# A change to a kernel

A Trainium2 kernel in raw Bass. Each change is traced through the code before it is run; then its result is given, and at the end why.

## The inputs

From the reference program:

~~~python
kernel_name = 'mk_conv_preact_d2_conv_nhwc256_r4_504b0c'
~~~

The reference program's inputs, by name, type and shape:

~~~text
x: float32 [32, 32, 32, 64]
L0_conv_q: float32 [2, 16]
L0_conv_Wk: float32 [64, 32]
L0_conv_Wv: float32 [64, 32]
L0_conv_Wmlp: float32 [32, 4]
L0_conv_alpha: float32 []
L0_conv_We: float32 [4, 3, 3, 64, 64]
L0_conv_be: float32 [4, 64]
L1_conv_Wr: float32 [64, 16]
L1_conv_br: float32 [16]
L1_conv_gamma: float32 [16]
L1_conv_beta: float32 [16]
L1_conv_mean: float32 [16]
L1_conv_var: float32 [16]
L1_conv_Ws: float32 [16, 144]
L1_conv_bs: float32 [144]
L1_conv_Wi: float32 [64, 64]
L1_conv_bi: float32 [64]
~~~

## The kernel

This version passes the check below. Parts that the changes do not touch are left out, as marked.

~~~python
from contextlib import ExitStack
import numpy as np
import concourse.bass as bass
from concourse import mybir
F32 = mybir.dt.float32
F32R = mybir.dt.float32r
BF16 = mybir.dt.bfloat16
ALU = mybir.AluOpType
ACT = mybir.ActivationFunctionType
AX = mybir.AxisListType
B, H, W, C = 32, 32, 32, 64
S = H * W
NP = B // 2
GP = NP // 2
QP = GP // 2
HW = S // 2
PW = W + 2
PS = PW * PW
K = 4
HEADS, DH = 2, 16
D = HEADS * DH
STEPS = 3
PHASES = 2 * STEPS
QUADS = PHASES * QP
LAST = PHASES - 2
TEMP = 1.5
TAPS = 9
# ... lines 28 to 35 left out
T = S // 128
CH = 4
BF16_ONE = 0x3F80
def att_uses():
    uses = [(0, ("gn", 0)), (0, ("scores", 0)), (1, ("values", 0)), (0, ("logits", 0))]
    def attention_map(q):
        return [(0, ("map", q, 0)), (1, ("map", q, 1))]
    uses += attention_map(0)
    uses += [(0, ("permute", 0))] + [(1, ("turn", 13)), (1, ("turn", 14)), (1, ("turn", 15)), (0, ("gn", 2))]
    uses += attention_map(1) + [(1, ("gn", 3))] + attention_map(2) + attention_map(3) + [(0, ("scores", 1)), (1, ("values", 1))]
    uses += [(0, ("logits", 1))] + attention_map(4)
    for p in range(1, PHASES - 1):
        if p == 1:
            uses += [(0, ("permute", 1))]
        uses += [(0, ("scores", p + 1)), (1, ("values", p + 1))] + attention_map(QP * p + 1)
        uses += [(0, ("logits", p + 1))] + attention_map(QP * p + 2) + attention_map(QP * p + 3)
        uses += [(0, ("permute", p + 1))] + attention_map(QP * p + 4)
    for j in range(1, QP):
# ... lines 54 to 60 stand in the diff
ROW = 3 * C
ROW_AT = (1, 0, 2)
class Use:
    def __init__(self, *key):
        at = [k for _, k in ATT_USES].index(key)
        self.unit = ATT_USES[at][0]
        self.before = sum(u == self.unit for u, _ in ATT_USES[:at])
# ... lines 68 to 70 left out
        self.eng, self.sem, self.base, self.n = eng, sem, 0, 0
# ... lines 72 to 81 left out
CUT = H // 2 + 1
SMALL = (4 + K) * D + 29 + K
# ... lines 84 to 89 left out
def chunk(c):
    return slice(c, GP, 2) if c < 2 else slice(CH * c, CH * c + CH)
ORDER = (0, 5, 1, 6, 2, 7, 3, 8, 4)
# ... lines 93 to 95 left out
def build(nc, A, out):
    ctx = ExitStack()
    with ctx:
        def sb(name, shape, dt=F32):
            return ctx.enter_context(nc.sbuf_tensor(name, shape, dt))
        def sem(name):
            return ctx.enter_context(nc.semaphore(name))
        xin = sb("xin", [128, NP, S])
        x = sb("x", [128, NP, S])
        experts = sb("experts", [128, K, 4 * ROW])
        comb = sb("comb", [128, 2, 2, 4 * ROW])
        xpad = sb("xpad", [128, 4, PW, PW])
# ... lines 108 to 110 left out
        sum_sel = cmp[:, :, :, :, :].rearrange("p a i e j -> p (a i e j)")[:, 0:(TAPS + 1) * 32].rearrange("p (t c) -> p t c", c=32)
        wse = sb("wse", [RR, TAPS, 128], F32R)
        row_sums = sb("row_sums", [128, 2, 2, H // 2, PW])
# ... lines 114 to 132 left out
        small = sb("small", [128, SMALL])
        wide = sb("wide", [128, 2 * 128 + 2 * C])
        def packed(tile, first, n):
            return tile[:, first:first + n]
# ... lines 137 to 139 left out
        be_s, earlier, rpar, below, alpha, bi_s = (
            packed(small, (4 + K) * D + first, n) for first, n in ((0, K), (K, K * K), (20, 5), (25, 2), (27, 1), (28, 1)))
        earlier = earlier.rearrange("p (a b) -> p a b", a=K)
# ... lines 143 to 151 left out
        stats = sb("stats", [128, NP, 2, 6])
# ... lines 153 to 168 left out
        stage = x[:, 0:3, :].rearrange("p a b -> p (a b)")
# ... lines 170 to 173 left out
        conv = ctx.enter_context(nc.psum_tensor("conv", [128, 2, S], F32))
        att = ctx.enter_context(nc.psum_tensor("att", [128, 2, S], F32))
# ... lines 176 to 216 left out
        comb_added = [sem("comb_added_a"), sem("comb_added_b")]
        conv_full = sem("conv_full")
        conv_emptied = sem("conv_emptied")
# ... lines 220 to 227 left out
        sums_ready = sem("sums_ready")
        differences_ready = sem("differences_ready")
        middle_full = sem("middle_full")
        middle_copied = sem("middle_copied")
        middle_read = sem("middle_read")
        scale_ready = sem("scale_ready")
        rounded = sem("rounded")
        reduced = sem("reduced")
        short_emptied = sem("short_emptied")
        edge_cleared = sem("edge_cleared")
# ... lines 238 to 243 stand in the diff
        misc_full = sem("misc_full")
        misc_free = sem("misc_free")
        xn_ready = sem("xn_ready")
        xi_ready = sem("xi_ready")
        r_ready = sem("r_ready")
        rhi_ready = sem("rhi_ready")
        rhi_copied = [sem("rhi_copied0"), sem("rhi_copied1")]
# ... lines 251 to 271 left out
        def sum_of(n, h):
            first = 64 * (n ^ h)
            return slice(first, first + 64), slice(n * HW, (n + 1) * HW)
        def img(ap):
            return ap.rearrange("p (a b) -> p a b", a=H)
        def inner(q, n):
            return xpad[:, 2 * (q % 2) + n, 1:H + 1, 1:W + 1]
        own = (slice(0, 64), slice(64, 128))
        def halves():
            return ((h, slice(h * HW, (h + 1) * HW)) for h in range(2))
        def slot(q, n):
            return (q // QP % 2) * GP + q % QP + QP * n
        def sections(q, h):
            return 2 * q + h + 1
        def final_parts(q, h):
            return 2 * (sections(q, h) - 2 * QP * LAST - 2 * sum(s < q for s in SHORT_FINAL))
# ... lines 288 to 299 stand in the diff
            return slice(first, first + C)
# ... lines 301 to 306 stand in the diff
            return sum(hurried(k) for k in range(q + 1))
        def added(q):
            return (K - 1) * (2 + min(q, GATHER_FROM - 1) + 1) + max(0, q - GATHER_FROM + 1)
        def modulated(eng, q):
            for n in range(2):
                use = Use("map", q, n)
                eng.wait_ge(att_free[use.unit], use.freed)
        CONSTS = [
            (experts[:, :, 0:TAPS * C], A["We"].rearrange("p (k t) -> p k t", k=K)),
# ... lines 316 to 326 left out
        def _(eng):
# ... lines 328 to 333 left out
            eng.dma_start(wide[:, :], A["c_wide"]).then_inc(wide_in, 16)
# ... lines 335 to 341 left out
            for n in range(GP):
                eng.wait_ge(turn_full, FIRST.index(n) + 1)
                load_pair(GP + n, n)
            def write_forms():
                eng.wait_ge(forms_ready, 4)
                table = forms[:, :, :].rearrange("k p c -> p k c")
                eng.dma_start(table[:, :, 4 * ROW:7 * ROW], experts[0:C, :, 0:3 * ROW]).then_inc(forms_out, 16)
                eng.dma_start(table[:, :, ROW:4 * ROW], experts[0:C, :, ROW:4 * ROW]).then_inc(forms_out, 16)
                eng.dma_start(table[:, :, 0:ROW], minus_forms[0:C, :, :]).then_inc(forms_out, 16)
            def chosen_of(q):
                p, j = divmod(q, QP)
# ... lines 353 to 356 left out
            def gather(q):
                at = iter(chosen_of(q))
                first, size = (0, 4 * ROW) if q in SHORT else (4 * ROW, TAPS * C)
                for n in range(2):
                    if q == GATHER_FROM:
                        for m in range(2):
                            eng.wait_ge(comb_added[m], added(q - 1))
                    else:
                        eng.wait_ge(comb_added[n], added(q - 1))
                    for m in range(2):
                        for r in range(TOP):
                            eng.dma_start(chosen[own[m], n, r, 0:size],
                                          forms[bass.ds(next(at), 1), :, first:first + size].rearrange("k p c -> (k p) c")).then_inc(gathered[n], 16)
# ... lines 370 to 373 left out
            eng.wait_ge(residual_added, residuals(QP * LAST + 2))
# ... lines 375 to 400 left out
        def _(eng):
# ... lines 402 to 404 left out
            def turn(k):
# ... lines 406 to 418 left out
                for t in range(T):
                    if k < GP:
                        for m in range(2):
                            last = nc.tensor.matmul(unit[own[m], 128 * t:128 * t + 128], ximg[k][:, m, t, :], ident[:, :],
                                                    start=True, stop=True)
                    else:
                        last = nc.tensor.transpose(unit[:, 128 * t:128 * t + 128], xpix[k % GP][:, t, :], ident[:, :])
                last.then_inc(full, 1)
            def group_average(c, pairs, n, averaged, value):
                if c == 1:
                    to, full = conv[:, 1, HW:HW + 2 * n], second_averaged
                    eng.wait_ge(turn_emptied, GP)
                else:
                    use = Use("gn", c)
                    claim(use)
                    to, full = att[:, use.unit, 0:2 * n], att_full[use.unit]
                eng.wait_ge(averaged, value)
                nc.tensor.matmul(to, pair_avg[:, :], mv[:, pairs, :], start=True, stop=True).then_inc(full, 1)
            def attend(p, name, weights):
# ... lines 438 to 445 left out
                for h, cols in halves():
                    for n in range(2):
                        if p > 1 and h == 1 and n == 1:
                            emptied(eng, QP * (p - 1) - 1, 1)
                        for i in range(QP):
                            last = nc.tensor.matmul(att[32 * i:32 * i + 32, use.unit, cols], weights[:, n, :],
                                                    x[:, (p % 2) * GP + 2 * i + n, cols], start=(n == 0), stop=(n == 1))
                last.then_inc(att_full[use.unit], 1)
            def first_attend(n):
# ... lines 455 to 459 left out
                for use, weights in zip(uses, (sw_first, uw_first)):
                    for h, cols in halves():
                        for i in range(QP):
                            last = nc.tensor.matmul(att[32 * i:32 * i + 32, use.unit, cols], weights[:, 2 * i + n, :],
                                                    xin[:, 2 * i + n, cols], start=(n == 0), stop=(n == 1))
                    if n == 1:
                        last.then_inc(att_full[use.unit], 1)
                if n == 1:
                    eng.wait_ge(nmr_ready, 2)
                    eng.wait_ge(turn_emptied, GP)
                    for m in range(2):
                        for i in range(QP):
                            last = nc.tensor.matmul(conv[32 * i:32 * i + 32, 1, 2 * HW - 1:2 * HW], uw[:, m, :],
                                                    nmr[:, 2 * i + m:2 * i + m + 1], start=(m == 0), stop=(m == 1))
                    last.then_inc(shift_full, 1)
            def first_map():
# ... lines 476 to 479 left out
                for h, cols in halves():
                    for m in range(2):
                        for n in range(2):
                            last = nc.tensor.matmul(att[own[m], uses[n].unit, cols], first_sel[own[n], m, :],
                                                    attn[own[n], cols], start=True, stop=True)
                            if h == 1 and m == 1:
                                last.then_inc(att_full[uses[n].unit], 1)
            def logits(p):
                use = Use("logits", p)
                claim(use)
                eng.wait_ge(gated_ready, p + 1)
                nc.tensor.matmul(att[:, use.unit, 0:GP * K], same_image[:, :], zt[:, :],
                                 start=True, stop=True).then_inc(att_full[use.unit], 1)
            def attention_map(q):
                uses = [Use("map", q, n) for n in range(2)]
                for use in uses:
                    claim(use)
                eng.wait_ge(parts_ready, q // QP + 1)
                for h, cols in halves():
                    for m in range(2):
                        for n in range(2):
                            last = nc.tensor.matmul(att[own[m], uses[n].unit, cols], map_sel[own[n], q % QP, m, :],
                                                    parts[own[n], cols], start=True, stop=True)
                            if h == 1 and m == 1:
                                last.then_inc(att_full[uses[n].unit], 1)
            def permute(p):
# ... lines 506 to 508 left out
                for n, rows, to in ((0, 0, 0), (1, 0, 1), (1, 1, 0), (0, 1, 1)):
                    last = nc.tensor.matmul(att[own[to], use.unit, HW * rows:HW * rows + QP * K],
                                            ident[own[rows], own[rows]],
                                            pack[own[rows], p % 2, QP * n:QP * n + QP, :], start=True, stop=True)
                last.then_inc(att_full[use.unit], 1)
            def project(k, s, m):
# ... lines 515 to 517 left out
                for h, cols in halves():
                    last = nc.tensor.matmul(att[own[h], 1, cols], wr[:, :], xn[s][:, cols], start=True, stop=True)
                last.then_inc(misc_full, 1)
            def project_xi(k, s, m):
# ... lines 522 to 524 left out
                for n in range(2):
                    for h, cols in halves():
                        rows, bank = sum_of(n, h)
                        for upper in range(2):
                            last = nc.tensor.matmul(att[rows.start + 32 * upper:rows.start + 32 * upper + 32, 1, bank],
                                                    wi[own[n], 64 * n + 32 * upper:64 * n + 32 * upper + 32],
                                                    xn[s][own[n], cols], start=True, stop=True)
                last.then_inc(misc_full, 1)
            def beside(p, j, h, t):
# ... lines 534 to 557 left out
                elif p < PHASES - 1:
# ... lines 559 to 563 left out
                    elif at == (0, 1, 2):
                        attention_map(q + 1)
                    elif at == (1, 0, 1):
                        logits(p + 1)
                    elif at in ((1, 0, 5), (2, 0, 3), (3, 1, 2)):
                        attention_map(q + 1)
                    elif at == (3, 0, 5):
                        permute(p + 1)
                else:
                    if at == (1, 0, 3):
                        attention_map(q + 1)
                    elif at == (3, 0, 6):
                        eng.wait_ge(att_free[1], sum(u == 1 for u, _ in ATT_USES))
                        project(0, 0, 0)
                    elif at == (3, 1, 2):
                        project_xi(0, 0, 1)
            def beside_short(p, j, at):
                q = QP * p + j
                if j == 0 and at == (0, 0):
                    if p == 1:
                        permute(1)
                    if p < PHASES - 1:
                        attend(p + 1, "scores", sw)
                        attend(p + 1, "values", uw)
                elif at == ((1, 0) if j == 0 else (0, 1)):
                    attention_map(q + 1)
                elif p == PHASES - 1 and j == 2 and at == (3, 0):
                    group_average(4, slice(0, GP), GP, late_mv_ready, GP)
            def convolve_short(p, j):
                q, w = QP * p + j, SHORT.index(QP * p + j)
                odd = [xpad[:, 2 * (q % 2) + n, 1:H + 1:2, :] for n in range(2)]
                even = [xpad[:, 2 * (q % 2) + n, 0:H:2, :] for n in range(2)]
                stages = ((0, 3, [row_sums[:, 0, n, :, :] for n in range(2)]), (1, 0, [row_sums[:, 1, n, :, :] for n in range(2)]),
                          (0, 1, even), (1, 2, odd))
                for n in range(2):
                    eng.wait_ge(comb_added[n], added(q))
                for m, (h, form, rows_in) in enumerate(stages):
                    if m < 2:
                        emptied(eng, q - 1, h)
                        eng.wait_ge(sums_ready, 2 * w + m + 1)
                        if m and q < GATHER_FROM:
                            eng.wait_ge(minus_ready, 2 * (w + 1))
                    else:
                        eng.wait_ge(differences_ready, 2 * w + m - 1)
                        eng.wait_ge(middle_read if h else middle_copied, 2 * (w + 1))
                    for kw in range(3):
                        for n, rows, to in ((0, 0, 0), (1, 0, 1), (1, 1, 0), (0, 1, 1)):
                            last = nc.tensor.matmul(
                                conv[own[to], h, HW * rows:HW * rows + HW],
                                comb[own[rows], q % 2, n, form * ROW + kw * C:form * ROW + kw * C + C],
                                rows_in[n][own[rows], :, kw:kw + W], start=(kw == 0), stop=(kw == 2))
                        if kw == 2:
# ... lines 616 to 621 stand in the diff
                if before > 0:
                    emptied(eng, q - 1, h)
                if q == 0 and h == 1:
                    eng.wait_ge(turn_emptied, EARLY)
                if q - 2 in SHORT and h == 0:
                    eng.wait_ge(edge_cleared, SHORT.index(q - 2) + 1)
                if q == 0 and h == 0:
                    eng.wait_ge(first_rows, 2)
                elif q == 0 or h == 0:
                    modulated(eng, q)
                    for n in range(2):
                        eng.wait_ge(comb_added[n], added(q))
                for t in range(TAPS):
                    kh, kw = divmod(t, 3)
                    if q == 0 and h == 0 and kw == 0:
                        for n in range(2):
                            eng.wait_ge(comb_added[n], (K - 1) * (kh + 1))
                    for n, rows, to in ((0, 0, 0), (1, 0, 1), (1, 1, 0), (0, 1, 1)):
                        last = nc.tensor.matmul(
                            conv[own[to], h, HW * rows:HW * rows + HW], comb[own[rows], q % 2, n, tap(t)],
                            xpad[own[rows], 2 * (q % 2) + n, kh + 16 * h:kh + 16 * h + 16, kw:kw + W],
                            start=(t == 0), stop=(t == TAPS - 1))
                    if t == TAPS - 1:
                        last.then_inc(conv_full, 1)
# ... lines 646 to 656 left out
            turn(8)
            first_attend(1)
            turn(9)
            logits(0)
            first_map()
            for k in range(GP + 2, EARLY):
                turn(k)
# ... lines 664 to 669 stand in the diff
                    for h in range(2):
                        convolve(p, j, h)
            eng.wait_ge(final_emptied, FINAL_PARTS - 2)
            for n in range(2):
                eng.wait_ge(att_free[n], sum(u == n for u, _ in ATT_USES))
            def turn_back(k, m):
                eng.wait_ge(misc_free, m)
                eng.wait_ge(fin_ready, k + 1)
                cols = fin.rearrange("c (p t) -> c t p", t=T)
                for t in range(T):
                    last = nc.tensor.transpose(att[:, 1, 128 * t:128 * t + 128], cols[:, t, :], ident[:, :])
                last.then_inc(misc_full, 1)
            def expand(k, s, i):
                e = k * TAPS + i
                unit = (s * TAPS + i) % 2
# ... lines 685 to 687 left out
                for h, cols in halves():
                    if not (isinstance(k, int) and k == 0 and i < 2):
                        eng.wait_ge(prod_ready, 2 * (e - 2) + h + 1)
                    nc.tensor.matmul(conv[:, unit, cols], wse[:, ORDER[i], :], rstk[s][0:RR, cols],
                                     start=True, stop=True).then_inc(exp_full, 1)
            def add_up(k, r):
                if r == 0 and k > 0:
                    eng.wait_ge(sum_emptied, PARTS_OF_SUM * k)
                eng.wait_ge(prod_ready, 2 * (k * TAPS + ROUNDS[r][-1] + 1))
                for i in ROUNDS[r]:
                    t = ORDER[i]
                    for n in range(2):
                        for h, cols in halves():
                            rows, bank = sum_of(n, h)
                            own_rows = slice(64 * n, 64 * n + 64)
                            for upper in (range(2) if t == TAPS // 2 else [int(t > TAPS // 2)]):
                                q = slice(rows.start + 32 * upper, rows.start + 32 * upper + 32)
                                last = nc.tensor.matmul(att[q, 0, bank], sum_sel[own_rows, t + upper, :],
                                                        prod[i][own_rows, cols], start=(r == 0), stop=(r == len(ROUNDS) - 1))
                last.then_inc(sum_done, 1)
            def involve(k, s, first=False, last=False):
# ... lines 709 to 718 left out
                if not last:
# ... lines 720 to 752 left out
        def _(eng):
            eng.dma_start(ident[:, :], A["c_ident"]).then_inc(turn_consts_in, 16)
            eng.dma_start(small[:, :], A["c_small"]).then_inc(soon_consts_in, 16)
# ... lines 756 to 787 left out
            def begin_combine(q):
                p, j = divmod(q, QP)
                if q >= 2:
                    eng.wait_ge(conv_full, sections(q - 2, 1))
                if j == 0 and p < 2:
                    eng.wait_ge(route_step, ROUTE_STEPS * p + WSEL_STEP)
                elif j == 0:
# ... lines 795 to 797 left out
                if q in SHORT:
                    if q < GATHER_FROM:
                        eng.wait_ge(forms_ready, 3)
                    taps = [slice(0, 4 * ROW)]
                elif q == 0:
                    taps = [slice(ROW_AT[kh] * ROW, (ROW_AT[kh] + 1) * ROW) for kh in range(3)]
                else:
                    taps = [slice(0, TAPS * C)]
                for cols in taps:
                    for n in range(int(hurried(q)), 2):
                        if q >= GATHER_FROM:
                            eng.wait_ge(gathered[n], 64 * (q - GATHER_FROM + 1))
                            first, weight = chosen[:, n, 0, cols], top_weight[:, p % 2, j + QP * n, 0:1]
                        else:
                            first, weight = experts[:, 0, cols], wsel[:, p % 2, j + QP * n, 0:1]
                        nc.scalar.activation(comb[:, q % 2, n, cols], first, ACT.Identity, scale=weight).then_inc(comb_begun[n], 1)
            def empty_conv(q, h):
                p, j = divmod(q, QP)
                eng.wait_ge(conv_full, sections(q, h))
                if j == 0 and h == 0:
                    eng.wait_ge(bias_ready, p + 1)
                for n in range(2):
                    nc.scalar.activation(x[:, slot(q, n), h * HW:(h + 1) * HW], conv[:, h, n * HW:(n + 1) * HW],
                                         ACT.Identity, bias=bias[:, p % 2, n, j:j + 1]).then_inc(conv_emptied, 1)
            def copy_middle(q):
                p, j = divmod(q, QP)
                if j == 0:
                    eng.wait_ge(bias_ready, p + 1)
                if q >= QP * (PHASES - 1):
# ... lines 827 to 834 stand in the diff
                    eng.wait_ge(scale_ready, p)
                    nc.scalar.activation(attn[:, :], attn[:, :], ACT.Copy, scale=soft[:, 6:7]).then_inc(attn_ready, 1)
                    eng.wait_ge(attn_ready, p + 1)
                    for m in range(2):
                        use = Use("map", QP * p - 1, m)
                        eng.wait_ge(att_full[use.unit], use.full)
                else:
                    eng.wait_ge(reduced, 2 * (p - 1) + n)
                nc.scalar.activation(parts[:, :], attn[:, :], ACT.Copy).then_inc(parts_ready if n == 2 else rounded, 1)
            def late_stats(q, n):
                k, before = slot(q, n), 2 * (q - QP * LAST) + n
                if q in SHORT:
# ... lines 847 to 849 left out
                part = stats[:, k, 0, 0:1]
# ... lines 851 to 856 left out
            def expanded_weights():
                late = Steps(eng, late_setup)
                eng.wait_ge(late_consts_in, 16 * len(LATE_CONSTS))
                late.then(nc.scalar.activation(
                    st_exp.rearrange("p (g j t) -> p g j t", g=G16, j=C // G16),
                    st_ws.rearrange("p (g t) -> p g t", g=G16).unsqueeze(2).to_broadcast([RR, G16, C // G16, TAPS]), ACT.Copy))
                for n in range(2):
                    late.then(nc.scalar.activation(st_bd[:, :, 64 * n:64 * n + 64], st_exp.rearrange("p (t c) -> p t c", t=TAPS),
# ... lines 865 to 902 left out
            for p in range(1, PHASES):
                for j in range(QP):
# ... lines 905 to 907 left out
                    if p < PHASES - 1 and j == 0:
                        exponentials(p + 1)
                    if q in SHORT:
                        copy_middle(q)
                    if p < PHASES - 1 and j == 1:
                        route_exp(p + 1)
                    if p < PHASES - 1 and j == 2:
                        round_attention(p + 1, 0)
# ... lines 916 to 923 stand in the diff
                            late_stats(q - 2, n)
                    if q == QP * (PHASES - 1) + 1:
                        expanded_weights()
            eng.wait_ge(nmr_ready, 5)
            eng.wait_ge(pads_zeroed, 4)
            def normalise2(k, s):
                nc.scalar.activation(xn[s], xin[:, k, :], ACT.Identity, bias=nmr[:, bass.ds(k, 1)],
                                     scale=rstd[:, bass.ds(k, 1)]).then_inc(xn_ready, 1)
            def empty_xi(s, m):
                eng.wait_ge(misc_full, m + 1)
                for n in range(2):
                    for h in range(2):
                        rows, bank = sum_of(n, h)
                        done = nc.scalar.activation(
                            xip[s][own[n], 1 + 16 * h:17 + 16 * h, 1:W + 1],
                            att[rows, 1, bank].rearrange("p (a b) -> p a b", b=W), ACT.Identity, bias=bi_s[rows, 0:1])
                done.then_inc(misc_free, 1)
            def empty_r(k, s, m):
# ... lines 942 to 944 left out
                for h, cols in halves():
                    done = nc.scalar.activation(r64[:, cols], att[own[h], 1, cols], ACT.Relu, bias=rsc[own[h], 3:4],
                                                scale=rsc[own[h], 1:2])
# ... lines 948 to 950 left out
            def empty_sum(k):
                eng.wait_ge(sum_done, len(ROUNDS) * (k + 1))
                for n in range(2):
                    for h, cols in halves():
                        rows, bank = sum_of(n, h)
                        nc.scalar.activation(fin[64 * n:64 * n + 64, cols], att[rows, 0, bank], ACT.Copy)\
# ... lines 957 to 963 left out
            def involve(k, s, first=False, last=False):
                m = 2 if first else 3 * k + 2
                if not last:
# ... lines 967 to 969 left out
                if not last:
                    empty_r(k + 1, 1 - s, m)
                    empty_xi(1 - s, m + 1)
                if not first:
                    empty_pix(k - 1, 1 - s, m if last else m + 2)
# ... lines 975 to 987 left out
            for n in range(2):
                rows, bank = sum_of(n, 1)
                nc.scalar.activation(fin[own[n], HW:S], att[rows, 0, bank], ACT.Copy).then_inc(last_copied, 1)
# ... lines 991 to 995 left out
        def _(eng):
# ... lines 997 to 1002 left out
            def group_norm(src, pairs, n, full, freed):
                avg = src.rearrange("p (k s) -> p k s", s=2)
                rows = mv[:, pairs, :]
# ... lines 1006 to 1117 left out
            def modulate(q, images=(0, 1)):
                if q >= 2:
                    eng.wait_ge(conv_full, sections(q - 2, 1))
                if q - 2 in SHORT:
                    v.memset(xpad[:, 2 * (q % 2):2 * (q % 2) + 2, 0, :], 0.0).then_inc(edge_cleared, 1)
                for n in images:
                    use = Use("map", q, n)
                    eng.wait_ge(att_full[use.unit], use.full)
                    v.scalar_tensor_tensor(inner(q, n), img(att[:, use.unit, :]), 1.0, img(x[:, slot(q, n), :]),
                                           ALU.add, ALU.mult).then_inc(att_free[use.unit], 1)
            def modulate_rows(q, lo, hi):
                for n in range(2):
# ... lines 1130 to 1133 left out
                    if hi == H:
# ... lines 1135 to 1137 left out
            def first_combine(kh):
                cols = slice(ROW_AT[kh] * ROW, (ROW_AT[kh] + 1) * ROW)
                for e in range(1, K):
                    for n in range(2):
                        if e == 1:
                            eng.wait_ge(comb_begun[n], kh + 1)
                        else:
                            eng.wait_ge(comb_added[n], (K - 1) * kh + e - 1)
                        v.scalar_tensor_tensor(comb[:, 0, n, cols], experts[:, e, cols], wsel[:, 0, QP * n, e:e + 1],
                                               comb[:, 0, n, cols], ALU.mult, ALU.add).then_inc(comb_added[n], 1)
            def sum_rows(q):
                w = SHORT.index(q)
                pads = xpad[:, 2 * (q % 2):2 * (q % 2) + 2, :, :]
                modulated(eng, q)
                if w:
# ... lines 1153 to 1162 stand in the diff
                    for n in range(2):
                        eng.wait_ge(comb_added[n], added(q))
# ... lines 1165 to 1185 stand in the diff
            def combine(q):
                p, j = divmod(q, QP)
                cols = slice(0, 4 * ROW if q in SHORT else TAPS * C)
                for e in range(1, K):
                    for n in range(2):
                        if e > 1:
                            eng.wait_ge(comb_added[n], (K - 1) * (2 + q) + e - 1)
                        else:
                            eng.wait_ge(comb_begun[n], 2 + q + 1)
                        v.scalar_tensor_tensor(comb[:, q % 2, n, cols], experts[:, e, cols], wsel[:, p % 2, j + QP * n, e:e + 1],
                                               comb[:, q % 2, n, cols], ALU.mult, ALU.add).then_inc(comb_added[n], 1)
            def combine_two(q):
                p, j = divmod(q, QP)
                cols = slice(0, 4 * ROW if q in SHORT else TAPS * C)
                def weight(n, r):
                    return top_weight[:, p % 2, j + QP * n, r:r + 1]
                if hurried(q):
                    eng.wait_ge(conv_full, sections(q - 2, 1))
                    eng.wait_ge(gathered[0], 64 * (q - GATHER_FROM + 1))
                    v.tensor_scalar(comb[:, q % 2, 0, cols], chosen[:, 0, 0, cols], weight(0, 0), None, ALU.mult)\
                        .then_inc(own_begun, 1)
                for n in range(2):
# ... lines 1208 to 1211 left out
                    v.scalar_tensor_tensor(comb[:, q % 2, n, cols], chosen[:, n, 1, cols], weight(n, 1),
                                           comb[:, q % 2, n, cols], ALU.mult, ALU.add).then_inc(comb_added[n], 1)
            def final(q, h):
                p, j = divmod(q, QP)
                eng.wait_ge(conv_full, sections(q, h))
                for n in range(2):
                    to = xin[:, slot(q, n), h * HW:(h + 1) * HW]
                    v.scalar_tensor_tensor(to, conv[:, h, n * HW:(n + 1) * HW], bias[:, p % 2, n, j:j + 1], to,
                                           ALU.add, ALU.add).then_inc(final_emptied, 1)
            def channel_stats(k):
                for n in range(2):
                    gn.then(v.bn_stats(stats[:, k, n, :], xin[:, k, n * HW:(n + 1) * HW]))
                v.bn_aggr(mv[:, k, :], stats[:, k, :, :]).then_inc(mv_ready, 1)
            def turned_stats(k):
                if k < GP:
                    eng.wait_ge(turn_emptied, FIRST.index(k) + 1)
                elif k < EARLY:
# ... lines 1229 to 1233 left out
            def add_residual(q):
                eng.wait_ge(short_emptied, 2 * SHORT.index(q) + 2)
                first = slot(q, 0)
                both = xin[:, first:first + QP + 1:QP, :]
                first = first if q < QP * (PHASES - 1) else SPARE
                v.tensor_tensor(both, both, x[:, first:first + QP + 1:QP, :], ALU.add).then_inc(residual_added, 1)
# ... lines 1240 to 1315 left out
            modulate_rows(0, CUT, H)
# ... lines 1317 to 1328 left out
            modulate(1)
# ... lines 1330 to 1335 left out
            modulate(2)
            modulate(3)
# ... lines 1338 to 1348 left out
            modulate(4)
# ... lines 1350 to 1353 left out
            for p in range(1, PHASES):
                for j in range(QP):
                    q = QP * p + j
                    attended = p < PHASES - 1
                    if q == QUADS - 1:
                        use = Use("gn", 4)
                        group_norm(att[:, use.unit, 0:2 * GP], slice(0, GP), GP, (att_full[use.unit], use.full), (att_free[use.unit], use.freed))
                        eng.wait_ge(late_lo, 2)
                        hi_of = wse[:, :, :].rearrange("p a b -> p (a b)")
# ... lines 1363 to 1369 stand in the diff
                        reduce_attention(p + 1, 0)
                    if q - 1 in SHORT_FINAL:
                        add_residual(q - 1)
                    if q + 1 < QUADS:
                        if j == 1 and attended:
                            read_logits(p + 1)
                            shift_logits(p + 1)
                        if q == QP:
                            row_max(p + 1)
                        (combine_two if q + 1 >= GATHER_FROM else combine)(q + 1)
                        if j == 0 and attended:
                            if q > QP:
                                row_max(p + 1)
# ... lines 1383 to 1393 stand in the diff
                        if q >= QP * LAST and q not in SHORT and j == 3:
                            final(q, 0)
                        if q not in SHORT:
                            modulate(q + 1)
                        if q >= QP * LAST and q not in SHORT and j < 3:
                            final(q, 0)
                        if q + 1 in SHORT:
# ... lines 1401 to 1406 stand in the diff
                        final_stats(q - 1)
            final(QUADS - 1, 1)
            eng.wait_ge(final_emptied, FINAL_PARTS)
            def product(k, s, i, first):
                e = k * TAPS + i
                unit = (s * TAPS + i) % 2
                kh, kw = divmod(ORDER[i], 3)
# ... lines 1414 to 1417 left out
                for h in range(2):
                    rows = slice(16 * h, 16 * h + 16)
                    eng.wait_ge(exp_full, 2 * e + h + 1)
                    v.tensor_tensor(img(prod[i])[:, rows, :], img(conv[:, unit, :])[:, rows, :],
                                    xip[s][:, kh + 16 * h:kh + 16 * h + 16, kw:kw + W], ALU.mult).then_inc(prod_ready, 1)
            def involve(k, s, first=False):
                for i in range(TAPS):
# ... lines 1425 to 1428 left out
            group_norm(att[:, 1, 0:2 * GP], slice(GP, NP), GP, (misc_full, 5), (misc_free, 5))
# ... lines 1430 to 1436 left out
            for n in range(2):
                rows, bank = sum_of(n, 0)
                v.tensor_tensor(fin[own[n], 0:HW], att[rows, 0, bank], xin[own[n], NP - 1, 0:HW], ALU.add).then_inc(last_added, 1)
            for n in range(2):
                eng.wait_ge(last_copied, n + 1)
                v.tensor_tensor(fin[own[n], HW:S], fin[own[n], HW:S], xin[own[n], NP - 1, HW:S], ALU.add).then_inc(last_added, 1)
            eng.wait_ge(last_turned, 2)
            eng.wait_ge(stored[1], (NP - 2) * 16)
            v.tensor_copy(pix[1][:, T // 2:T, :], att[:, 1, HW:S].rearrange("p (t c) -> p t c", t=T // 2)).then_inc(last_emptied[1], 1)
        @block.gpsimd
        def _(eng):
# ... lines 1448 to 1450 left out
            v.memset(xpad[:, :, :, :], 0.0).then_inc(pads_in, 1)
# ... lines 1452 to 1469 left out
            def row_forms():
                middle, upper, lower, plus = (experts[:, :, n * ROW:(n + 1) * ROW] for n in range(4))
                eng.wait_ge(consts_in, CONSTS_IN)
                v.tensor_tensor(plus, upper, lower, ALU.add).then_inc(forms_ready, 1)
# ... lines 1474 to 1479 left out
                v.tensor_tensor(minus_forms[:, :, :], plus, middle, ALU.subtract).then_inc(forms_ready, 1)
# ... lines 1481 to 1534 left out
            v.tensor_tensor(bd, bd, wse[:, :, :].rearrange("p a b -> p (a b)").bitcast(F32), ALU.subtract).then_inc(late_lo, 1)
# ... lines 1536 to 1568 left out
def constants():
# ... lines 1570 to 1576 left out
    for t in range(TAPS):
        for c in range(C):
            upper, o = divmod((t * C + c) // TAPS, 32)
# ... lines 1580 to 1592 left out
def small_constants(a):
# ... lines 1594 to 1597 left out
    def both(v):
# ... lines 1599 to 1626 left out
~~~

## The check

Each version is built for the chip and then run in the instruction-level simulator with its race detector on. The run must end, and the outputs must be finite and agree with the reference within bounds. A version can fail by a data race, a semaphore race, a deadlock, NaN or inf, wrong values, a read of memory that it has not written, or a refusal by the build. The simulator fills memory that was never written with NaN and refuses most reads of bytes that still belong to an earlier tile.

## Change 1, to the kernel above

~~~diff
--- before.py
+++ after.py
@@ -54,7 +54,8 @@
         uses += attention_map(QP * (PHASES - 1) + j)
     return uses + [(0, ("gn", 4))]
 ATT_USES = att_uses()
-SHORT = tuple(QP * p + j for p in range(1, PHASES) for j in (0, 2))
+HALF = tuple(QP * p + 1 for p in (2, 3))
+SHORT = tuple(sorted(HALF + tuple(QP * p + j for p in range(1, PHASES) for j in (0, 2))))
 SHORT_FINAL = tuple(q for q in SHORT if q >= QP * LAST)
 FINAL_PARTS = 2 * 2 * (2 * QP - len(SHORT_FINAL))
 SPARE = 3
@@ -238,6 +239,7 @@
         residual_added = sem("residual_added")
         final_emptied = sem("final_emptied")
         mv_ready = sem("mv_ready")
+        half_ready = sem("half_ready")
         late_mean = sem("late_mean")
         late_mv_ready = sem("late_mv_ready")
         pads_zeroed = sem("pads_zeroed")
@@ -288,12 +290,15 @@
         def residuals(q):
             return sum(s <= q for s in SHORT_FINAL)
         def emptied(eng, q, h):
-            if q in SHORT:
+            if q in HALF and h == 0:
+                eng.wait_ge(short_emptied, 2 * SHORT.index(q) + 2)
+            elif q in SHORT and q not in HALF:
                 eng.wait_ge(short_emptied, 2 * SHORT.index(q) + h + 1)
             elif q >= QP * LAST:
                 eng.wait_ge(final_emptied, final_parts(q, h))
             else:
-                eng.wait_ge(conv_emptied, 2 * (sections(q, h) - 2 * sum(s < q for s in SHORT)))
+                by_pairs = 2 * sum(s < q for s in SHORT) - sum(s < q for s in HALF) + int(q in HALF)
+                eng.wait_ge(conv_emptied, 2 * (sections(q, h) - by_pairs))
         def tap(t):
             kh, kw = divmod(t, 3)
             first = ROW_AT[kh] * ROW + kw * C
@@ -301,6 +306,15 @@
         def rows_of(q, h):
             first = slot(q, 0) if q < QP * (PHASES - 1) else SPARE
             return x[:, first:first + QP + 1:QP, :].rearrange("p n (r e c) -> p n r e c", e=2, c=W)[:, :, :, h, :]
+        def pairs_of(q):
+            return H // 4 if q in HALF else H // 2
+        def quarter(unit):
+            return unit.rearrange("p (n m r c) -> p n m r c", n=2, m=2, c=W)
+        half_pieces = ((0, 0, 3, stats[:, :, :, :].rearrange("p k n s -> p (k n s)")), (1, 0, 2, packed(wide, 2 * 128, 2 * C)),
+                       (1, 2, 3, packed(small, 2 * D, C)))
+        def half_weights(n, kw):
+            piece, first = next((piece, first) for image, first, end, piece in half_pieces if image == n and first <= kw < end)
+            return piece[:, (kw - first) * C:(kw - first + 1) * C]
         def hurried(q):
             return q - 1 in SHORT and q % QP == QP - 1 and q < QP * LAST
         def hurried_upto(q):
@@ -616,6 +630,49 @@
                             last.then_inc(middle_full if m < 2 else conv_full, 1)
                         else:
                             beside_short(p, j, (m, kw))
+            def convolve_half(p, j):
+                q, w = QP * p + j, SHORT.index(QP * p + j)
+                even, odd = ([xpad[:, 2 * (q % 2) + n, first:first + H // 2:2, :] for n in range(2)] for first in range(2))
+                images = ((0, 0, 0), (1, 0, 1), (1, 1, 0), (0, 1, 1))
+                def stage(m, form, rows_in):
+                    for kw in range(3):
+                        for n, rows, to in images:
+                            first = HW * rows + HW // 2 * m
+                            last = nc.tensor.matmul(
+                                conv[own[to], 0, first:first + HW // 2],
+                                comb[own[rows], q % 2, n, form * ROW + kw * C:form * ROW + kw * C + C],
+                                rows_in[n][own[rows], :, kw:kw + W], start=(kw == 0), stop=(kw == 2))
+                    return last
+                def taps_of(first, end):
+                    for t in range(first, end):
+                        kh, kw = divmod(t, 3)
+                        for n, rows, to in images:
+                            weights = half_weights(n, kw)[own[rows], :] if kh == 1 else comb[own[rows], q % 2, n, tap(t)]
+                            last = nc.tensor.matmul(
+                                conv[own[to], 1, HW * rows:HW * rows + HW], weights,
+                                xpad[own[rows], 2 * (q % 2) + n, kh + 16:kh + 32, kw:kw + W],
+                                start=(t == 0), stop=(t == TAPS - 1))
+                    return last
+                for n in range(2):
+                    eng.wait_ge(comb_added[n], added(q))
+                emptied(eng, q - 1, 0)
+                for m, form in ((0, 3), (1, 0)):
+                    eng.wait_ge(sums_ready, 2 * w + m + 1)
+                    stage(m, form, [row_sums[:, m, n, 0:H // 4, :] for n in range(2)]).then_inc(middle_full, 1)
+                    if m == 0:
+                        logits(p + 1)
+                emptied(eng, q - 1, 1)
+                modulated(eng, q)
+                taps_of(0, 3)
+                attention_map(q + 1)
+                eng.wait_ge(half_ready, len(half_pieces) * (HALF.index(q) + 1))
+                taps_of(3, 5)
+                for m, form, rows_in in ((0, 1, even), (1, 2, odd)):
+                    eng.wait_ge(differences_ready, 2 * w + m + 1)
+                    eng.wait_ge(middle_read if m else middle_copied, 2 * (w + 1))
+                    last = stage(m, form, rows_in)
+                last.then_inc(conv_full, 1)
+                taps_of(5, TAPS).then_inc(conv_full, 1)
             def convolve(p, j, h):
                 q = QP * p + j
                 before = sections(q, h) - 2
@@ -664,6 +721,9 @@
             eng.wait_ge(turn_emptied, GP + 2)
             for p in range(PHASES):
                 for j in range(QP):
+                    if QP * p + j in HALF:
+                        convolve_half(p, j)
+                        continue
                     if QP * p + j in SHORT:
                         convolve_short(p, j)
                         continue
@@ -827,8 +887,9 @@
                     eng.wait_ge(residual_added, residuals(q - 1))
                 eng.wait_ge(middle_full, 2 * SHORT.index(q) + 1)
                 for n in range(2):
-                    nc.scalar.activation(rows_of(q, 1)[:, n, :, :],
-                                         conv[:, 0, n * HW:(n + 1) * HW].rearrange("p (r c) -> p r c", c=W),
+                    size = W * pairs_of(q)
+                    nc.scalar.activation(rows_of(q, 1)[:, n, 0:pairs_of(q), :],
+                                         conv[:, 0, n * HW:n * HW + size].rearrange("p (r c) -> p r c", c=W),
                                          ACT.Identity, bias=bias[:, p % 2, n, j:j + 1]).then_inc(middle_copied, 1)
             def round_attention(p, n):
                 if n == 0:
@@ -916,8 +977,8 @@
                     if p < PHASES - 1 and j == 3:
                         round_attention(p + 1, 1)
                         round_attention(p + 1, 2)
-                    if p < LAST and q not in SHORT:
-                        for h in range(2):
+                    if p < LAST and (q not in SHORT or q in HALF):
+                        for h in range(int(q in HALF), 2):
                             empty_conv(q, h)
                     if q - 2 >= QP * LAST:
                         for n in range(2):
@@ -1153,10 +1214,10 @@
                     eng.wait_ge(middle_full, 2 * w)
                 else:
                     eng.wait_ge(forms_out, 16 * FORMS_WRITTEN)
-                v.tensor_tensor(row_sums[:, 0, :, :, :], pads[:, :, 1:H + 1:2, :], pads[:, :, 2:H + 2:2, :], ALU.add)\
-                    .then_inc(sums_ready, 1)
-                v.tensor_tensor(row_sums[:, 1, :, :, :], pads[:, :, 2:H + 2:2, :], pads[:, :, 1:H + 1:2, :], ALU.subtract)\
-                    .then_inc(sums_ready, 1)
+                count = pairs_of(q)
+                upper, lower = pads[:, :, 1:2 * count + 1:2, :], pads[:, :, 2:2 * count + 2:2, :]
+                v.tensor_tensor(row_sums[:, 0, :, 0:count, :], upper, lower, ALU.add).then_inc(sums_ready, 1)
+                v.tensor_tensor(row_sums[:, 1, :, 0:count, :], lower, upper, ALU.subtract).then_inc(sums_ready, 1)
             def subtract_rows(q):
                 pads = xpad[:, 2 * (q % 2):2 * (q % 2) + 2, :, :]
                 if q < GATHER_FROM:
@@ -1165,21 +1226,37 @@
                         v.tensor_tensor(comb[:, q % 2, n, 0:ROW], comb[:, q % 2, n, 3 * ROW:4 * ROW], comb[:, q % 2, n, 0:ROW],
                                         ALU.subtract).then_inc(minus_ready, 1)
                 eng.wait_ge(sums_ready, 2 * SHORT.index(q) + 2)
+                count = 2 * pairs_of(q)
                 for first in range(2):
-                    rows = pads[:, :, first:H + first:2, :]
-                    v.tensor_tensor(rows, rows, pads[:, :, first + 2:H + first + 1:2, :], ALU.subtract)\
+                    rows = pads[:, :, first:count + first:2, :]
+                    v.tensor_tensor(rows, rows, pads[:, :, first + 2:count + first + 1:2, :], ALU.subtract)\
                         .then_inc(differences_ready, 1)
             def middle_rows(q):
                 eng.wait_ge(middle_full, 2 * SHORT.index(q) + 2)
                 eng.wait_ge(middle_copied, 2 * SHORT.index(q) + 2)
                 both = conv[:, 1, :].rearrange("p (n r c) -> p n r c", n=2, c=W)
-                v.tensor_tensor(rows_of(q, 0), rows_of(q, 1), both, ALU.add).then_inc(middle_read, 1)
-                v.tensor_tensor(rows_of(q, 1), rows_of(q, 1), both, ALU.subtract).then_inc(middle_read, 1)
+                if q in HALF:
+                    both = quarter(conv[:, 0, :])[:, :, 1, :, :]
+                upper, lower = (rows_of(q, h)[:, :, 0:pairs_of(q), :] for h in range(2))
+                v.tensor_tensor(upper, lower, both, ALU.add).then_inc(middle_read, 1)
+                v.tensor_tensor(lower, lower, both, ALU.subtract).then_inc(middle_read, 1)
                 eng.wait_ge(middle_read, 2 * SHORT.index(q) + 2)
             def finish_rows(q, h):
-                eng.wait_ge(conv_full, sections(q, h))
+                eng.wait_ge(conv_full, sections(q, 0 if q in HALF else h))
                 both = conv[:, h, :].rearrange("p (n r c) -> p n r c", n=2, c=W)
-                v.tensor_tensor(rows_of(q, h), rows_of(q, h), both, ALU.subtract if h else ALU.add).then_inc(short_emptied, 1)
+                if q in HALF:
+                    both = quarter(conv[:, 0, :])[:, :, h, :, :]
+                rows = rows_of(q, h)[:, :, 0:pairs_of(q), :]
+                v.tensor_tensor(rows, rows, both, ALU.subtract if h else ALU.add).then_inc(short_emptied, 1)
+            def middle_weights(q):
+                if HALF.index(q):
+                    eng.wait_ge(conv_full, sections(HALF[HALF.index(q) - 1], 1))
+                for n in range(2):
+                    eng.wait_ge(comb_added[n], added(q))
+                for n, first, end, piece in half_pieces:
+                    cols = slice(first * C, end * C)
+                    v.tensor_tensor(piece, comb[:, q % 2, n, 3 * ROW:4 * ROW][:, cols], comb[:, q % 2, n, 0:ROW][:, cols],
+                                    ALU.subtract).then_inc(half_ready, 1)
             def reduce_attention(p, n):
                 eng.wait_ge(rounded, 2 * (p - 1) + n + 1)
                 v.scalar_tensor_tensor(attn[:, :], parts[:, :], below[:, n:n + 1], attn[:, :], ALU.mult, ALU.add).then_inc(reduced, 1)
@@ -1363,7 +1440,8 @@
                         v.scalar_tensor_tensor(hi_of, hi_of.bitcast(F32), masks[:, 3:4], st_bd.rearrange("p t c -> p (t c)"),
                                                ALU.mult, ALU.add).then_inc(wse_ready, 1)
                     if q - 1 in SHORT:
-                        finish_rows(q - 1, 1)
+                        if q not in HALF and q - 1 not in HALF:
+                            finish_rows(q - 1, 1)
                     elif q - 1 >= QP * LAST and q != QP * (PHASES - 1):
                         final(q - 1, 1)
                     if j == 3 and attended:
@@ -1383,11 +1461,18 @@
                             weigh(p + 1)
                         if q in SHORT:
                             ahead = (0,) if j == 0 or q == QUADS - 2 else (0, 1)
-                            modulate(q + 1, ahead)
-                            middle_rows(q)
+                            if q in HALF:
+                                middle_rows(q)
+                                modulate(q + 1)
+                                for h in range(2):
+                                    finish_rows(q, h)
+                            else:
+                                modulate(q + 1, ahead)
+                                middle_rows(q)
                             if ahead == (0,):
                                 modulate(q + 1, (1,))
-                            finish_rows(q, 0)
+                            if q not in HALF:
+                                finish_rows(q, 0)
                         if j == 3 and attended:
                             reduce_attention(p + 1, 1)
                             permuted(p + 1)
@@ -1401,6 +1486,9 @@
                             sum_rows(q + 1)
                             if q == QP * (PHASES - 1) - 1:
                                 final(q, 1)
+                            if q + 1 in HALF:
+                                finish_rows(q, 1)
+                                middle_weights(q + 1)
                             subtract_rows(q + 1)
                     if q == QUADS - 1:
                         final(q, 0)
~~~

### Trace

1. Hunks in order.
- H1: `HALF`, and `SHORT` enlarged. NP=16, GP=8, QP=4, PHASES=6, LAST=4, so HALF=(9,13) and SHORT=(4,6,8,9,10,12,13,14,16,18,20,22). SHORT_FINAL and FINAL_PARTS are unchanged.
- H2: new semaphore `half_ready`.
- H3: `emptied` thresholds on `short_emptied` and `conv_emptied`.
- H4: `pairs_of`, `quarter`, `half_pieces` (bytes of `stats`, `wide`, `small`), `half_weights`.
- H5: `convolve_half`, new PE code on `conv` unit 0 (four column quarters) and unit 1.
- H6: dispatch to `convolve_half`.
- H7: `copy_middle` sizes.
- H8: `empty_conv(q, 1)` runs for HALF.
- H9: `sum_rows` counts.
- H10: `subtract_rows`, `middle_rows`, `finish_rows`, new `middle_weights`.
- H11 to H13: VectorE order in the main loop.

2. `conv_emptied` counts. ScalarE adds 2 per `empty_conv`: q=0..3 give 16, q=5 gives 20, q=7 gives 24, q=9 (h=1 only) gives 26, q=11 gives 28 and 30, q=13 gives 32.
- `emptied(9,1)`: by_pairs = 2·3 − 0 + 1 = 7, sections = 20, 2·13 = 26. It matches.
- `emptied(11,0)`: by_pairs = 2·5 − 1 = 9, sections = 23, value 28. It matches.
- `emptied(13,1)`: by_pairs = 12 − 1 + 1 = 12, sections = 28, value 32. It matches.
- `short_emptied` gets 2 per SHORT quad. `finish_rows(8,1)` moved into the `q + 1 in HALF` block, and `emptied(8,1)` waits for 6. PE reaches that wait after both middle stages, which need only `sums_ready` 7 and 8, given by `sum_rows(9)` just before. No cycle forms here.

3. The shapes of the pieces. `stats` is 16·2·6 = 192 = 3·C columns, `wide[256:384]` is 2·C, and `small[64:128]` is C. All are F32 SBUF with element-aligned starts. Are these bytes still live at q=8? `late_stats` uses `stats` only from q−2 ≥ 16, and it follows ScalarE waits on `conv_full` past q=13. What `wide[256:384]` and `small[64:128]` hold is in lines left out, so this cannot be settled.

4. PSUM layout for q=9. `conv[:, 0, :]` is 1024 fp32, two banks: columns 0..511 and 512..1023. `first = HW * rows + HW // 2 * m`, so m=0 writes columns 0..255 and 512..767, and m=1 writes 256..511 and 768..1023. Both stages share each bank on all four quadrants, since `to` covers both halves. In `convolve_short` the two stages used different units, h=0 and h=1, so their banks were disjoint.

5. Do the start flags break accumulation? Each `stage` runs kw=0..2 to completion before the next `start=(kw == 0)`. Each (rows, to) pair is its own bank × quadrant set. The Trainium skill, page "PSUM — Partial Sum Buffer", says a first matmul clears written-bits, not data, over the bank. The finished m=0 sums stay readable, and every later group begins with its own start. The numbers survive.

6. Is ScalarE's read ordered against stage m=1? `copy_middle(9)` waits `middle_full` ≥ 2·3+1 = 7, met when stage(0,3) ends, then reads `conv[:, 0, n*HW : n*HW+256]` on 128 partitions.
- PE after that increment issues `logits(3)`, waits `sums_ready` ≥ 8, and runs stage(1,0) into columns 256..511 and 768..1023 of the same two banks.
- `sums_ready` ≥ 8 comes from VectorE's `sum_rows(9)` and says nothing about ScalarE's copy.
- `logits(3)` holds `claim(use)` and `gated_ready` ≥ 4. `claim` is left out. It concerns the `att` unit, last used by ("map", 9, 0), released by `modulate(9)` in iteration 8. The producer of `gated_ready` is left out. On VectorE, `read_logits(3)` comes in iteration 9, after `logits(3)`.
- The only PE wait on `middle_copied` in `convolve_half` is `eng.wait_ge(middle_read if m else middle_copied, 2 * (w + 1))`, and it comes much later.
- No printed line orders the ScalarE read and the TensorE write in either direction. The columns are disjoint, but the same page states that a different address in the same bank × quadrant still collides. This is a PSUM bank conflict in the printed code.

7. A second pair of the same kind. Stage(0,1) waits `middle_copied` ≥ 8 and `differences_ready` ≥ 7, then writes columns 0..255. `middle_rows(9)` on VectorE reads `quarter(conv[:, 0, :])[:, :, 1, :, :]`, columns 256..511, after `middle_full` ≥ 8 and `middle_copied` ≥ 8.
- `middle_read` is awaited only for m=1.
- Earlier PE waits, after the middle stages, were `emptied(8,1)`, `modulated(9)`, `half_ready` ≥ 3, and the claims and the `parts_ready` wait in `attention_map(10)`. For unit 0 the previous use is ("logits", 3), freed by `read_logits(3)`, which precedes `middle_rows(9)`. For unit 1 it is ("map", 9, 1).
- None of these follows `middle_rows(9)`, so the VectorE read and the TensorE write to the same banks are unordered.

8. `xpad` in place. `subtract_rows(9)` with count=16 writes rows 0,2..14 and 1,3..15, and reads up to row 16. `taps_of` reads rows kh+16..kh+31, which is 16 and above, so the writes miss them. Row 0 is re-zeroed by `modulate(11)`, as 9 is in SHORT. `edge_cleared` increments come in SHORT order, and `convolve(11,0)` waits index(9)+1 = 4. For q=10, `modulate(10)` clears row 0 for q=8 before the later `subtract_rows(10)` on the same engine, the pattern that q=6 had with q=4.

9. Weights. Form 0 of `comb` holds plus − middle for gathered quads (`table[:, :, 0:ROW]` ← `minus_forms`). `middle_weights` computes plus − form 0 = middle, and kh=0 and kh=2 use `ROW_AT` 1 and 2, both inside the gathered range. This holds if 9 ≥ GATHER_FROM, whose value is left out. `half_ready` gives 3 then 6, matching the waits, and the rewrite at q=13 waits `conv_full` ≥ 20.

10. Deadlock check, iteration 9. `middle_rows(9)` needs both middle stages and `copy_middle(9)`, all reachable. `modulate(10)` needs `attention_map(10)`, issued after `taps_of(0, 3)`. `finish_rows(9, h)` waits `conv_full` ≥ 19, given after stage(1,2), which needs `middle_read` ≥ 8, already done. `hurried(11)` waits `conv_full` ≥ 20 in iteration 10, reachable. No cycle shows in the printed lines.

11. Weighing. The counts close, the values trace correctly, and no wait cycle appears. The contents of the reused `wide` and `small` bytes remain unseen. The first fault met is step 6: at q=9 the ScalarE read of `conv` unit 0 and stage(1,0)'s writes share banks with no ordering edge, whatever the schedule. Step 7 follows with VectorE. The forecast is a data race in the form of a PSUM bank conflict.

Verdict before the run: it fails with a data race (chance of passing: 12 in 100).

### Result

The version failed with a data race.

~~~text
PsumBankConflict: PSUM bank conflict (core 0): Activation READ(conv) and the earlier PE WRITE(conv) both use PSUM bank 0, partitions 0-31, and nothing orders them: the earlier instruction is PE instruction #1025 and engine Activation is only synchronized with PE instructions through #1015.
Prior Instruction I-3569 :  PE Matmult out=[dt.float32@conv_set+256:[[2048, 64], [1, 256]]] in=[dt.float32@row_sums_set+1090:[[2176, 64], [34, 8], [1, 32]], dt.float32@comb_set+1664:[[3072, 64], [1, 64]]] start_tensor_calc=False stop_tensor_calc=True tile_size=(64, 64) tile_position=(0, 0) 
Current Instruction I-6799 : ACT Activation wait:S[middle_full]>=7 out=[dt.float32@x_set+1056:[[16384, 128], [64, 8], [1, 32]]] in=[dt.float32@conv_set:[[2048, 128], [1, 256]], dt.float32@bias_set+1:[[16, 128], [1, 1]], 1, 0] func=ActivationFunctionType.Identity  update:S[middle_copied]++1
~~~

## Trying a fix

Step 6 found this: ACT's copy, released by `middle_full` 7 and synchronized through PE #1015, shares bank 0 with PE #1025, `stage(1, 0)` writing from column 256. That stage must wait for `middle_copied`; step 7's pair needs `middle_read` before `stage(0, 1)`.

~~~diff
--- before.py
+++ after.py
@@ -659,4 +659,6 @@
                 for m, form in ((0, 3), (1, 0)):
                     eng.wait_ge(sums_ready, 2 * w + m + 1)
+                    if m:
+                        eng.wait_ge(middle_copied, 2 * (w + 1))
                     stage(m, form, [row_sums[:, m, n, 0:H // 4, :] for n in range(2)]).then_inc(middle_full, 1)
                     if m == 0:
@@ -670,5 +672,5 @@
                 for m, form, rows_in in ((0, 1, even), (1, 2, odd)):
                     eng.wait_ge(differences_ready, 2 * w + m + 1)
-                    eng.wait_ge(middle_read if m else middle_copied, 2 * (w + 1))
+                    eng.wait_ge(middle_read, 2 * (w + 1))
                     last = stage(m, form, rows_in)
                 last.then_inc(conv_full, 1)
~~~

At quad 9 both waits ask for 8, which `copy_middle(9)` and `middle_rows(9)` supply before either engine needs a later PE stage, so no cycle should arise. Both final stages then write only after the VectorE read, and `conv_full` 19 follows them. The remaining risk is a second fault in the reused bytes of `wide` and `small`, or in the left-out lines; it is moderate against an otherwise closed set of counts. Chance of passing: 79 in 100.

The patched version passed the check.

The run confirms that the two edits together pass the check, with the rest of change 1 kept; the patched version was not run on a chip. They cure the fault by real waits. Given up is the overlap of `stage(1, 0)` with the copy and of `stage(0, 1)` with `middle_rows`. Neither edit was run alone. The code shows another place for the first: a `middle_full` wait one higher in `copy_middle` for HALF quads.

## Why change 1 failed

The rule comes from the Trainium skill, page "PSUM — Partial Sum Buffer": two engines that access one bank × quadrant at the same time collide, even on disjoint columns. Before the change the same wait was safe because `convolve_short` wrote its second middle stage to unit 1, in other banks.

A chip would be harmed when the accesses overlap: that page reports an error status and mostly wrong data for the colliding reader (not run on a chip).

The trace in hindsight. Step 6 decided it: it named the wait at 7, the ScalarE read and stage m=1's unordered write to the same banks. Step 8 is false in one number: `subtract_rows(9)` reads up to row 17, not 16, since `pads[:, :, first + 2:count + first + 1:2, :]` with first=1 and count=16 takes rows 3..17; its writes still end at row 15, so its conclusion holds. Step 2's "need only" is too narrow: the middle stages also wait for `comb_added` and `emptied(8,0)`, and `logits(3)` stands between them; no cycle follows from that.

Step 6 leaned on left-out lines (`claim`, the producer of `gated_ready`); the message shows they order nothing here. Step 7's second fault, `middle_rows` against stage(0,1), was not reported by any run; the patched version closes it by waiting `middle_read` before both final stages. Step 7 assumed which instruction frees ("logits", 3).

Steps 3 and 9 rested on unseen lines (the old contents of `wide` and `small`, `GATHER_FROM`). The patched version leaves that code unchanged and passes, which settles both in the simulator only.

To carry over. When a change packs two matmul results into column halves of one PSUM bank, check that every access to either half by one engine, read or write, is ordered, before or after, against every access by another engine to that bank × quadrant, not only against the write that produced its own columns.
